# A change to a kernel

A Trainium2 kernel in raw Bass. Each change is traced through the code before it is run; then its result is given, and at the end why.

## The inputs

From the reference program:

~~~python
kernel_name = 'mk_cond_seq_d1_seqx_r4_a2fa7e'
~~~

The reference program's inputs, by name, type and shape:

~~~text
x: float32 [2, 1024, 256]
cond_1024: float32 [2, 256]
mask_BxS_bk0: bool [2, 1024]
L0_cond_qkv_w: float32 [256, 768]
L0_cond_proj_w: float32 [256, 256]
L0_cond_proj_b: float32 [256]
L0_cond_fc1_w: float32 [256, 1024]
L0_cond_fc1_b: float32 [1024]
L0_cond_fc2_w: float32 [1024, 256]
L0_cond_fc2_b: float32 [256]
L0_cond_ada1_w: float32 [256, 256]
L0_cond_ada1_b: float32 [256]
L0_cond_ada2_w: float32 [256, 1536]
L0_cond_ada2_b: float32 [1536]
~~~

## The kernel

This version passes the check below. Parts that the changes do not touch are left out, as marked.

~~~python
from contextlib import ExitStack
import numpy as np
import concourse.bass as bass
from concourse import mybir
F32 = mybir.dt.float32
BF16 = mybir.dt.bfloat16
F32R = mybir.dt.float32r
I32 = mybir.dt.int32
U8 = mybir.dt.uint8
ALU = mybir.AluOpType
ACT = mybir.ActivationFunctionType
AX = mybir.AxisListType
NB, S, C, H = 2, 1024, 256, 16
D = C // H
FF = 4 * C
EPS = 1e-5
P = 128
KC = C // P
HC = P // D
T = NB * S
BLK = 512
KB = 256
NKB = S // KB
KEYS_FAST = KB
KT = KB // P
UNITS = NB * H // 4
QT = S // P
CHUNKS = 8
ROWS = 100
ONE_ROW, MAX_ROW = 96, 97
LEAD_USES = 26
FASTER = 4
WARM_UP = 9
SPLIT_LAG = 4
LAST_STEPS = 11
MASKED = 1.0e30
Q_PARTS = (0, 1, 2, 0, 1, 0)
K_PARTS = (0, 0, 0, 1, 1, 2)
def cond_block(nc, xT, x, cT, mask, mask_cols, ident, wqkv, wp, bp, w1, b1, w2, b2, wa1, ba1, wa2, ba2, out):
    mods_dram = nc.dram_tensor("modulation", (NB, 6 * C), F32, kind="Internal").ap()
    recip_dram = nc.dram_tensor("reciprocals", (4, HC, S), F32, kind="Internal").ap()
    ot_dram = nc.dram_tensor("attention_rows", (UNITS, P, S), F32, kind="Internal").ap()
    with ExitStack() as ctx:
        def sb(name, shape, dt):
            return ctx.enter_context(nc.sbuf_tensor(name, shape, dt))
        def sem(name):
            return ctx.enter_context(nc.semaphore(name))
        def view(region, at, shape, dt=F32):
            size = int(np.prod(shape)) * (1 if dt == F32 else 0.5)
            v = region[:, at:at + int(size)]
            if dt != F32:
                v = v.bitcast(dt)
            names = "abcd"[:len(shape)]
            if len(shape) > 1:
                v = v.rearrange(f"p ({' '.join(names)}) -> p {' '.join(names)}",
                                **{n: s for n, s in zip(names, shape)})
            return v
        r_ots = sb("r_ots", [P, 2 * S], F32)
        ots = view(r_ots, 0, [2, S])
# ... lines 60 to 73 left out
        ba1s = sb("ba1s", [P, KC], F32)
        bps = sb("bps", [P, C], F32)
        b2s = sb("b2s", [P, C], F32)
        mods = sb("mods", [P, NB, 6, C], F32)
        mrows = mods[0:NB, 0, :, :].rearrange("b m c -> b (m c)")
# ... lines 79 to 94 left out
        PS = ctx.enter_context(nc.psum_tensor("PS", [P, 8, BLK], F32))
# ... lines 96 to 99 left out
        with ExitStack() as first:
            def sb1(name, shape, dt):
                return first.enter_context(nc.sbuf_tensor(name, shape, dt))
# ... lines 103 to 117 left out
        w2p = [sb(f"w2_{n}", [P, FF // P, C], F32R) for n in ("high", "low")]
        y1 = sb("y1", [P, 4, C], F32)
        x1 = [sb(f"x1_{i}", [P, 4, C], F32) for i in range(2)]
        x1Th = sb("x1T_high", [P, KC, BLK], F32R)
        hidh = sb("hidden_high", [P, FF // P, BLK], F32R)
        xb = [sb(f"x_block{i}", [P, 4, C], F32) for i in range(2)]
        x1Tl = sb("x1T_low", [P, KC, BLK], F32R)
        y2 = sb("y2", [P, 4, C], F32)
        resid = [sb(f"residual{i}", [P, 4, C], F32) for i in range(2)]
        fin1 = sb("result1", [P, 4, C], F32)
        hidl = sb("hidden_low", [P, FF // P, BLK], F32R)
        hid = sb("hidden", [P, 4, BLK], F32)
        fin = [sb("result0", [P, 4, C], F32), fin1]
        w_loaded, x_loaded = [sem(f"w_loaded{i}") for i in range(3)], [sem(f"x_loaded{i}") for i in range(4)]
        mrow_loaded = sem("mrow_loaded")
# ... lines 133 to 152 left out
        den_dma, recip_done, recip_dma = sem("den_dma"), sem("recip_done"), sem("recip_dma")
        attn_ready = sem("attn_ready")
        flag_step = sem("flag_step")
        sp_passed = sem("sp_passed")
        dve_step = sem("dve_step")
        g_x, g_proj, g_hi, g_mid, g_lo, g_kdma = (sem(n) for n in ("g_x", "g_proj", "g_hi", "g_mid", "g_lo", "g_kdma"))
        g_mx, g_red, g_min = (sem(n) for n in ("g_mx", "g_red", "g_min"))
        g_nm, g_nmT, g_nmTe, g_mdma = (sem(n) for n in ("g_nm", "g_nmT", "g_nmTe", "g_mdma"))
        g_rest, g_vm, g_vcol, g_vu, g_zero, g_zdma, g_old = (sem(n) for n in (
            "g_rest", "g_vm", "g_vcol", "g_vu", "g_zero", "g_zdma", "g_old"))
        g_st, g_exp, g_pv, g_add, g_store = (sem(n) for n in ("g_st", "g_exp", "g_pv", "g_add", "g_store"))
        xb_loaded, out_dma = [sem("xb_loaded0"), sem("xb_loaded1")], [sem("out_dma0"), sem("out_dma1")]
        y1_mm, x1T_mm, fc1_mm, fc2_mm = (sem(n) for n in ("y1_mm", "x1T_mm", "fc1_mm", "fc2_mm"))
        y1_set, x1_done, y2_set, fin_done = (sem(n) for n in ("y1_set", "x1_done", "y2_set", "fin_done"))
        w_high, w_split = sem("w_high"), sem("w_split")
        x1Tl_set = sem("x1Tl_set")
        x1T_set, gelu_done = sem("x1T_set"), sem("gelu_done")
        xb_set, resid_set, hidl_set = sem("xb_set"), sem("resid_set"), sem("hidl_set")
        STEPS = UNITS * CHUNKS
        ITEMS = [("q", 0, 0, 0), ("q", 0, 0, 1), ("k", 0), ("k", 1), ("v", 0), ("v", 1), ("q", 0, 1, 0), ("q", 0, 1, 1),
                 ("q", 1, 0, 0), ("q", 1, 0, 1), ("q", 1, 1, 0), ("q", 1, 1, 1)]
        SPLITS = [it for it in ITEMS if it[0] != "v"]
        bank_of = {it: n % 8 for n, it in enumerate(ITEMS)}
        ITEMS_FIRST = 6
        WEIGHTS_AT = 33
        PROJECT_AT = STEPS - 10
        X1T_BANK = ((6, 0), (6, 7))
        N_Q = len(Q_PARTS) * 16
        G_KDMA = 16 * (KC * len(K_PARTS) + NB)
        def parts_of(item):
            if item[0] == "k":
                return ksp[:, item[1]]
            _, b, c, half = item
            return qsp[:, (2 * b + c) % 3, :, half * BLK:(half + 1) * BLK]
        USES = []
        for u in range(UNITS):
            for s_ in range(2 * QT):
                USES.append(("scores", u, s_ // 2, s_ % 2))
                if u and s_ == SPLIT_LAG - 1:
                    USES.append(("transpose", u - 1))
        USES.append(("transpose", UNITS - 1))
        use_of = {use: n for n, use in enumerate(USES)}
        def uses_before(g):
            if g > STEPS - LAST_STEPS:
                return len(USES)
            return min(LEAD_USES + -(-(2 * QT + 1) * g // CHUNKS) + min(g, FASTER), len(USES) - 1)
        def chunk_of(k):
            return k // 4, k % 2, k // 2 % 2
        ORDER = [("item", 8, 0), ("ada1",), ("item", 9, 0), ("item", 10, 2), ("uses", 2), ("item", 11, 3), ("uses", 2),
                 ("ada2", 0, 3), ("uses", 2), ("ada2", 1, 3), ("uses", 2), ("ada2", 2, 3), ("uses", LEAD_USES - 22)]
        ADA2_BANKS = (7, 0, 1)
        def walk(on_item, on_ada1, on_ada2, on_use):
            used = 0
            for what, *arg in ORDER:
                if what == "ada1":
                    on_ada1()
                    continue
                for _ in range(arg[-1]):
                    on_use(used)
                    used += 1
                if what == "item":
                    on_item(arg[0])
                elif what == "ada2":
                    on_ada2(arg[0])
        RECIP_AT = tuple(uses_before(16 * v + 25) for v in range(2))
        def weights(n):
            if n < 4:
                return [w[:, :, 2 * P * n:2 * P * (n + 1)] for w in (w1s, *w1p)]
            return [w[:, 2 * (n - 4):2 * (n - 3), :] for w in (w2s, *w2p)]
        def nothing(*_):
            pass
        block = ctx.enter_context(nc.Block())
        def sp_wait(signal, value):
            nc.sync.wait_ge(signal, value)
            nc.sync.sem_inc(sp_passed, 1)
        def general_sp(sp, xv, k_rows, load_rows):
            xg = xTs[:, :, 0:NB * KB].rearrange("p k (b t) -> p k b t", b=NB)
            def project(k, kb):
                for b in range(NB):
                    sp.dma_start(xg[:, :, b, :], xv[:, :, b, bass.ds(kb * KB, KB)]).then_inc(g_x, 16)
                sp_wait(g_lo, k + 1)
                for c in range(KC):
                    k_rows(c, g_kdma)
                for b in range(NB):
                    sp.dma_start(kst[ONE_ROW:ONE_ROW + 1, :, b, :],
                                 mbias[0:1, b:b + 1, bass.ds(kb * KB, KB)].to_broadcast([1, H, KB])).then_inc(g_kdma, 16)
                sp_wait(g_kdma, G_KDMA * (k + 1))
            with sp.Fori(0, NKB) as kb:
                project(kb, kb)
                sp_wait(g_mx, 2 * QT * UNITS * kb + 2 * QT * UNITS)
            with sp.Fori(0, UNITS) as u:
                sp_wait(g_nmTe, u + 1)
                sp.dma_start(qst[MAX_ROW:ROWS, bass.ds(4 * u, 4), :], nmT[:, 0, :]).then_inc(g_mdma, 16)
                sp_wait(g_mdma, 16 * (u + 1))
# ... lines 247 to 261 left out
        def general_pe(pe, scores, scores_T, with_v):
            def project(k, with_values):
                pe.wait_ge(g_x, 32 * k + 32)
                xg = xTs[:, :, 0:NB * KB]
                for c in range(KC):
                    for kc in range(KC):
                        last = nc.tensor.matmul(PS[:, c, :], wqkvs[:, kc, C + P * c:C + P * (c + 1)], xg[:, kc, :],
                                                start=kc == 0, stop=kc == KC - 1)
                if with_values:
                    for b in range(NB):
                        for kt in range(KT):
                            for kc in range(KC):
                                last = nc.tensor.matmul(PS[:, 2 + b, kt * C:(kt + 1) * C],
                                                        xg[:, kc, KB * b + P * kt:KB * b + P * (kt + 1)],
                                                        wqkvs[:, kc, 2 * C:3 * C], start=kc == 0, stop=kc == KC - 1)
                last.then_inc(g_proj, 1)
            for v in range(4):
                pe.wait_ge(q_dma[v], N_Q)
            pe.wait_ge(red_done, LEAD_USES)
            pe.wait_ge(rest_done, len(SPLITS))
            pe.wait_ge(mods_raw, 3)
            with pe.Fori(0, NKB) as kb:
# ... lines 284 to 301 left out
            with pe.Fori(0, NKB) as kb:
                project(kb + NKB, True)
                for b in range(NB):
                    with pe.Fori(0, 4) as g:
# ... lines 306 to 310 left out
                        for k in range(CHUNKS):
                            scores_T(k % 2, b, g, k).then_inc(g_st, 1)
                            pe.wait_ge(g_exp, n + k + 1)
                            with_v(k, lambda kt, h: vunit[:, kt, 32 * h:32 * (h + 1)]).then_inc(g_pv, 1)
                            if k % 4 == 3:
                                pe.wait_ge(g_add, 2 * UNITS * kb + 2 * u + k // 4 + 1)
        def general_dve(dve, split_maxima):
            def parts_of_k(k):
                dve.wait_ge(g_hi, k + 1)
                nc.vector.tensor_tensor(rest[:, :, :], PS[:, 0:2, :], ksp[:, :, 0, :], ALU.subtract).then_inc(g_rest, 1)
                dve.wait_ge(g_rest, k + 1)
                nc.vector.tensor_copy(ksp[:, :, 1, :], rest[:, :, :]).then_inc(g_mid, 1)
                dve.wait_ge(g_mid, k + 1)
                nc.vector.tensor_tensor(ksp[:, :, 2, :], rest[:, :, :], ksp[:, :, 1, :], ALU.subtract).then_inc(g_lo, 1)
            dve.wait_ge(nm_split, 5)
            nc.vector.memset(nmall[:, :, :], 3.0e38).then_inc(g_min, 1)
            with dve.Fori(0, NKB) as kb:
                parts_of_k(kb)
                with dve.Fori(0, UNITS) as u:
# ... lines 330 to 338 left out
                    old = nmall[:, bass.ds(u, 1), :].rearrange("p o m -> p (o m)")
                    nc.vector.tensor_tensor(old, old, nmax[:, 0, :, :].rearrange("p i t -> p (i t)"), ALU.min).then_inc(g_min, 1)
            dve.wait_ge(g_min, NKB * UNITS + 1)
            with dve.Fori(0, UNITS) as u:
# ... lines 343 to 347 left out
            with dve.Fori(0, NKB) as kb:
# ... lines 349 to 351 left out
                for b in range(NB):
                    for kt in range(KT):
                        nc.vector.tensor_scalar(vaug[:, 4 * b:4 * (b + 1), kt, :, 0:D],
                                                PS[:, 2 + b, C * kt:C * (kt + 1)].rearrange("p (g i d) -> p g i d", i=4, d=D),
                                                maskb[:, b, kt:kt + 1], None, ALU.mult)
                        for g in range(4):
                            last = nc.vector.tensor_copy(vaug[:, 4 * b + g, kt, :, D:2 * D],
                                                         maskb[:, b, kt:kt + 1][:, :, None].to_broadcast([P, 4, D]))
                last.then_inc(g_vm, 1)
                with dve.Fori(0, UNITS) as u:
                    for half in range(2):
                        dve.wait_ge(g_pv, CHUNKS * UNITS * kb + CHUNKS * u + 4 * half + 4)
                        if half == 0:
                            dve.wait_ge(g_old, 16 * UNITS * kb + 16 * u + 16)
                        nc.vector.tensor_tensor(ots[:, 1, BLK * half:BLK * (half + 1)], PS[:, 7, :],
                                                ots[:, 0, BLK * half:BLK * (half + 1)], ALU.add).then_inc(g_add, 1)
        def reciprocal_of(dve, v):
            dve.wait_ge(den_dma, 16 * v + 16)
            nc.vector.reciprocal(denom[:, :], denom[:, :]).then_inc(recip_done, 1)
        def split_maxima(eng, ops, src, at, signal, base):
            rs = nmrest[:, at, :]
            ops.tensor_copy(nmsp[:, at, 0, :], src).then_inc(signal, 1)
            eng.wait_ge(signal, base + 1)
            ops.tensor_tensor(rs, src, nmsp[:, at, 0, :], ALU.subtract).then_inc(signal, 1)
            eng.wait_ge(signal, base + 2)
            ops.tensor_copy(nmsp[:, at, 1, :], rs).then_inc(signal, 1)
            eng.wait_ge(signal, base + 3)
            ops.tensor_tensor(rs, rs, nmsp[:, at, 1, :], ALU.subtract).then_inc(signal, 1)
            eng.wait_ge(signal, base + 4)
            ops.tensor_copy(nmsp[:, at, 2, :], rs).then_inc(signal, 1)
        @block.sync
        def _(sp):
            wv = wqkv.rearrange("(k p) n -> p k n", p=P)
            xv = xT.rearrange("(k p) t -> p k t", p=P)
            def load_w(i):
                sp.dma_start(wqkvs[:, :, C * i:C * (i + 1)], wv[:, :, C * i:C * (i + 1)]).then_inc(w_loaded[i], 16)
            def load_block(i):
                sp.dma_start(xTs[:, :, i * BLK:(i + 1) * BLK], xv[:, :, i * BLK:(i + 1) * BLK]).then_inc(x_loaded[i], 16)
# ... lines 390 to 399 left out
            for b in range(NB):
                sp.dma_start(kst[ONE_ROW:ONE_ROW + 1, :, b, :],
                             mbias[0:1, b:b + 1, S - KB:S].to_broadcast([1, H, KB])).then_inc(rows_dma, 16)
            sp.dma_start(kst[MAX_ROW:ROWS, :, :, :],
                         ones[0:1, None, :].to_broadcast([1, (ROWS - MAX_ROW) * H * NB * KB // S, S])).then_inc(rows_dma, 16)
            sp.dma_start(qst[ONE_ROW:ONE_ROW + 1, :, :],
                         ones[0:1, None, :].to_broadcast([1, UNITS * 4, S])).then_inc(rows_dma, 16)
            sp.dma_start(cTs[:, :, :], cT.rearrange("(k p) b -> p k b", p=P)).then_inc(ada_loaded, 16)
            sp.dma_start(wa1s[:, :, :], wa1.rearrange("(k p) n -> p k n", p=P)).then_inc(ada_loaded, 16)
            sp.dma_start(ba1s[:, :], ba1).then_inc(ada_loaded, 16)
            def stack_q(b, c):
                sp.wait_ge(lo_done, SPLITS.index(("q", b, c, 1)) + 1)
                for n, part in enumerate(Q_PARTS):
                    sp.dma_start(qst[D * n:D * (n + 1), H * b + HC * c:H * b + HC * (c + 1), :],
                                 qsp[:, (2 * b + c) % 3, part, :]).then_inc(q_dma[2 * b + c], 16)
            def k_rows(c, signal):
                for n, part in enumerate(K_PARTS):
                    sp.dma_start(kst[D * n:D * (n + 1), HC * c:HC * (c + 1), :, :],
                                 ksp[:, c, part, :].rearrange("p (b t) -> p b t", b=NB)).then_inc(signal, 16)
            def stack_k(c):
                sp.wait_ge(lo_done, SPLITS.index(("k", c)) + 1)
                k_rows(c, k_dma[c])
# ... lines 422 to 425 left out
            stack_k(1)
            sp.dma_start(ba2s[0:NB, :], ba2[None, :].to_broadcast([NB, 6 * C])).then_inc(ba2_loaded, 16)
            stack_q(1, 0)
            stack_q(1, 1)
            def mlp_loads():
                sp.dma_start(wps[:, :, :], wp.rearrange("(k p) n -> p k n", p=P)).then_inc(mlp_loaded, 16)
                sp.dma_start(bps[:, :], bp[None, :].to_broadcast([P, C])).then_inc(mlp_loaded, 16)
                sp.dma_start(w1s[:, :, :], w1.rearrange("(k p) n -> p k n", p=P)).then_inc(mlp_loaded, 16)
                sp.dma_start(b1s[:, :], b1).then_inc(mlp_loaded, 16)
                sp.dma_start(w2s[:, :, :], w2.rearrange("(k p) n -> p k n", p=P)).then_inc(mlp_loaded, 16)
                sp.dma_start(b2s[:, :], b2[None, :].to_broadcast([P, C])).then_inc(mlp_loaded, 16)
            xd = x.rearrange("(t p) c -> p t c", p=P)
            od = out.rearrange("(t p) c -> p t c", p=P)
            def load_x(t):
                sp.dma_start(xb[t % 2][:, :, :], xd[:, 4 * t:4 * t + 4, :]).then_inc(xb_loaded[t % 2], 16)
            def modulation():
                sp.wait_ge(mods_set, 7)
                sp.dma_start(mods_dram, mrows).then_inc(mrows_dma, 16)
                sp.wait_ge(mrows_dma, 16)
                sp.dma_start(mods[:, :, :, :].rearrange("p b m c -> p (b m c)"),
                             mods_dram.rearrange("b n -> (b n)")[None, :].to_broadcast([P, NB * 6 * C])).then_inc(mods_dma, 16)
            def stack_maxima(u):
                sp.wait_ge(red_done, use_of["transpose", u] + 1)
                sp.dma_start(qst[MAX_ROW:ROWS, 4 * u:4 * u + 4, :], nmT[:, u % 2, :]).then_inc(m_dma, 16)
            def rows_out(u):
                sp.wait_ge(ot_evac, 2 * u + 2)
                sp.dma_start(ot_dram[u, :, :], ots[:, u % 2, :]).then_inc(ot_dma[u % 2], 16)
            def load_rows(v, wait=sp.wait_ge):
                rows = ot_dram[bass.ds(2 * v, 2), :, :].rearrange("g (i r) t -> (g i) r t", r=2 * D)
                sp.dma_start(denom[:, :], rows[:, D, :].rearrange("h (s t) -> h s t", t=HC * S // P)).then_inc(den_dma, 16)
                sp.dma_start(numer[:, :], rows[:, 0:D, :]).then_inc(nd_dma, 16)
                wait(recip_done, v + 1)
                back = recip_dram[bass.ds(v, 1), :, :].rearrange("o h t -> (o h) t")
                sp.dma_start(back, denom[:, :]).then_inc(recip_dma, 16)
                wait(recip_dma, 16 * v + 16)
                sp.dma_start(recips[:, :], back[:, None, :].to_broadcast([HC, D, S])).then_inc(nd_dma, 16)
            with nc.sync.register("sp_flag") as r:
                sp.wait_ge(consts, 5)
# ... lines 464 to 472 left out
                        if u == 0:
                            modulation()
                        if u == 4:
                            load_x(0)
                            load_x(1)
                        if u % 2 == 1:
                            for s_ in ot_dma:
                                sp.wait_ge(s_, 16 * (u // 2 + 1))
                            if u > 1:
                                sp.wait_ge(attn_ready, u // 2)
                            load_rows(u // 2)
                with sp.If_ne(r, 0):
                    mlp_loads()
                    modulation()
                    general_sp(sp, xT.rearrange("(k p) (b t) -> p k b t", p=P, b=NB), k_rows, load_rows)
                    load_x(0)
                    load_x(1)
            for t in range(4):
                if t < 2:
                    sp.wait_ge(x1_done, t + 1)
                    load_x(t + 2)
                if t < 3:
                    sp.wait_ge(fin_done, t + 1)
                    sp.dma_start(od[:, 4 * t:4 * t + 4, :], fin[t % 2][:, :, :]).then_inc(out_dma[t % 2], 16)
            for half in range(2):
                sp.wait_ge(fin_done, half + 4)
                sp.dma_start(od[:, 12 + 2 * half:14 + 2 * half, :],
                             fin[1][:, 2 * half:2 * half + 2, :]).then_inc(out_dma[1], 16)
            sp.wait_ge(out_dma[0], 32)
            sp.wait_ge(out_dma[1], 48)
        @block.gpsimd
        def _(pool):
            def low_weights(n):
                pool.wait_ge(w_high, n + 1)
                w, high, low = weights(n)
                nc.gpsimd.tensor_tensor(low, w, high, ALU.subtract).then_inc(w_split, 1)
            def low_parts(n):
                pool.wait_ge(mid_done, n + 1)
                parts = parts_of(SPLITS[n])
                nc.gpsimd.tensor_tensor(parts[:, 2, :], rest[:, n % 2, :], parts[:, 1, :], ALU.subtract).then_inc(lo_done, 1)
            def add_bias(n):
                pool.wait_ge(ba2_loaded, 16)
                pool.wait_ge(mods_raw, n + 1)
                m = mrows[:, BLK * n:BLK * (n + 1)]
                nc.gpsimd.tensor_tensor(m, m, ba2s[0:NB, BLK * n:BLK * (n + 1)], ALU.add).then_inc(mods_set, 1)
            def split(u):
                at = u % 2
                pool.wait_ge(red_done, use_of["scores", u, QT - 1, 1] + 1)
                if u >= 2:
                    pool.wait_ge(mx_done, use_of["transpose", u - 2] + 1)
                split_maxima(pool, nc.gpsimd, nmax[:, at, :, :].rearrange("p i t -> p (i t)"), at, nm_split, 5 * u)
            for n in range(ITEMS_FIRST):
                low_parts(n)
            walk(lambda n: low_parts(SPLITS.index(ITEMS[n])), nothing, nothing,
                 lambda n: split(0) if USES[n] == ("scores", 0, QT - 1, 1) else None)
            def fold():
                for n in range(3):
                    add_bias(n)
                pool.wait_ge(mods_set, 3)
                for h0 in (0, 3):
                    gate = mrow[:, h0 + 2, :]
                    nc.gpsimd.tensor_tensor(mrow[:, h0, :], mrow[:, h0, :], gate, ALU.mult)
                    nc.gpsimd.tensor_tensor(mrow[:, h0 + 1, :], mrow[:, h0 + 1, :], gate, ALU.mult).then_inc(mods_set, 1)
                pool.wait_ge(mods_set, 5)
                for h0 in (0, 3):
                    nc.gpsimd.tensor_tensor(mrow[:, h0 + 1, :], mrow[:, h0 + 1, :], mrow[:, h0 + 2, :], ALU.add).then_inc(mods_set, 1)
            def normalise(v, n):
                pool.wait_ge(nd_dma, 32 * n)
                nc.gpsimd.tensor_tensor(attn[:, bass.ds(v, 1), :].rearrange("p o t -> p (o t)"),
                                        numer[:, :], recips[:, :], ALU.mult).then_inc(attn_ready, 1)
            def shift_x(t):
                if t == 0:
                    pool.wait_ge(mods_dma, 16)
                pool.wait_ge(xb_loaded[t % 2], 16 * (t // 2 + 1))
                nc.gpsimd.tensor_tensor(xb[t % 2][:, :, :], xb[t % 2][:, :, :],
                                        mods[:, t // 2, 0:1, :].to_broadcast([P, 4, C]), ALU.add).then_inc(xb_set, 1)
            def hidden_low(t, features=range(FF // P)):
                for f in features:
                    n = FF // P * t + f
                    pool.wait_ge(gelu_done, n + 1)
                    nc.gpsimd.tensor_tensor(hidl[:, f, :], hid[:, n % 4, :], hidh[:, f, :], ALU.subtract).then_inc(hidl_set, 1)
# ... lines 554 to 595 left out
            def residual(t):
                if t == 0:
                    pool.wait_ge(attn_ready, 4)
                if t >= 2:
                    pool.wait_ge(fin_done, t - 1)
                pool.wait_ge(x1_done, t + 1)
                nc.gpsimd.tensor_tensor(resid[t % 2][:, :, :], x1[t % 2][:, :, :],
                                        mods[:, t // 2, 3:4, :].to_broadcast([P, 4, C]), ALU.add).then_inc(resid_set, 1)
            residual(0)
            residual(1)
# ... lines 606 to 612 left out
        def _(pe):
# ... lines 614 to 617 left out
            def item(n, between=nothing):
# ... lines 619 to 623 left out
                if it[0] == "v":
# ... lines 625 to 629 left out
                    last.then_inc(v_done, 1)
                    return
                if it[0] == "q":
                    _, b, c, half = it
                    pe.wait_ge(x_loaded[2 * b + half], 16)
                else:
                    c = it[1]
                    pe.wait_ge(x_loaded[1], 16)
# ... lines 638 to 650 left out
            def ada1():
                pe.wait_ge(ada_loaded, 16 * 3)
                pe.wait_ge(rest_done, SPLITS.index(ITEMS[7]) + 1)
                for m in range(KC):
                    for k in range(KC):
                        last = nc.tensor.matmul(PS[:, 7, NB * m:NB * (m + 1)], wa1s[:, k, P * m:P * (m + 1)],
                                                cTs[:, k, :], start=k == 0, stop=k == KC - 1)
                last.then_inc(ada1_done, 1)
# ... lines 659 to 671 left out
            def at_head(ap, h):
                return ap[:, bass.ds(h, 1), :].rearrange("p o t -> p (o t)")
            def scores(bank, b, g, i, tile):
                return nc.tensor.matmul(bank, at_head(qst[0:MAX_ROW, :, P * tile:P * (tile + 1)], 16 * b + 4 * g + i),
                                        at_head(kst[0:MAX_ROW, :, b, :], 4 * g + i), start=True, stop=True)
            def scores_T(slot_, b, g, k):
                half, pr, kt = chunk_of(k)
                for i in range(2 * pr, 2 * pr + 2):
                    last = nc.tensor.matmul(PS[:, 2 * slot_ + i % 2, :],
                                            at_head(kst[0:ROWS, :, b, P * kt:P * (kt + 1)], 4 * g + i),
                                            at_head(qst[0:ROWS, :, BLK * half:BLK * (half + 1)], 16 * b + 4 * g + i),
                                            start=True, stop=True)
                return last
            def with_v(k, v_of):
                half, pr, kt = chunk_of(k)
                for i in range(2):
                    h = 2 * pr + i
                    last = nc.tensor.matmul(PS[32 * h:32 * (h + 1), 7, :], v_of(kt, h),
                                            probs[:, k % 4, i, :], start=kt == 0, stop=kt == KT - 1, tile_position=(0, 32 * h))
                return last
            def use(n):
# ... lines 693 to 699 left out
                if what == "transpose":
# ... lines 701 to 703 left out
                    last = nc.tensor.transpose(PS[0:96, 4 + n % 3, 0:P // 2].bitcast(BF16),
                                               nmsp[:, u % 2, :, :].rearrange("p s m -> p (s m)"), identb[:, :])
                else:
                    qt, pr = rest_
                    if u % 2 == 0 and qt == 0 and pr == 0:
                        pe.wait_ge(q_dma[u // 2], N_Q)
                        if u < 4:
                            pe.wait_ge(k_dma[u // 2], 16 * len(K_PARTS))
                    for i in range(2):
                        last = scores(PS[:, 4 + n % 3, KB * i:KB * (i + 1)], u // 4, u % 4, 2 * pr + i, qt)
                last.then_inc(mx_done, 1)
            def project_tile(t, tile):
                if t == 0 and tile == 0:
                    pe.wait_ge(mlp_loaded, 16 * 6)
                if tile == 0:
                    pe.wait_ge(attn_ready, 2 * (t // 2) + 2)
                if tile % 2 == 0 and t >= 1:
                    pe.wait_ge(y1_set, 2 * t - 1 + tile // 2)
                at = BLK * (t % 2) + P * tile
                for c in range(KC):
                    last = nc.tensor.matmul(PS[:, 4 + tile // 2, C * (tile % 2):C * (tile % 2 + 1)],
                                            attn[:, 2 * (t // 2) + c, at:at + P], wps[:, c, :],
                                            start=c == 0, stop=c == KC - 1)
                if tile % 2:
                    last.then_inc(y1_mm, 1)
            def transpose_x1(t, c):
                pe.wait_ge(x1_done, t + 1)
                if t >= 1:
                    pe.wait_ge(x1Tl_set, 2 * t)
                for tile in range(4):
                    last = nc.tensor.transpose(PS[:, X1T_BANK[min(t, 1)][c], P * tile:P * (tile + 1)],
                                               x1[t % 2][:, tile, P * c:P * (c + 1)], identf[:, :])
                last.then_inc(x1T_mm, 1)
            def products(g):
                u, k = g // CHUNKS, g % CHUNKS
                pe.wait_ge(exp_done, g + 2)
                if g == 0:
                    pe.wait_ge(v_evac, NB * KT)
                    pe.wait_ge(mods_raw, 1)
                if g % 4 == 0 and g:
                    pe.wait_ge(ot_evac, g // 4)
                for k_ in (k, k + 1):
                    last = with_v(k_, lambda kt, h: vaug[:, u, kt, h, :])
                last.then_inc(pv_done, 1)
            def chunk_pair(g):
                u, k = g // CHUNKS, g % CHUNKS
                uses = list(range(uses_before(g), uses_before(g + 2)))
                if g == 0:
                    pe.wait_ge(rest_done, len(SPLITS))
                    pe.wait_ge(mods_raw, 3)
                if k == 0:
# ... lines 755 to 765 left out
                if g == PROJECT_AT:
                    pe.wait_ge(red_done, len(USES))
                    for tile in range(4):
                        project_tile(0, tile)
            for n in range(8):
                item(n)
            used = 0
            for what, *arg in ORDER:
# ... lines 774 to 778 left out
                def uses_between(run=run):
                    for n in run:
                        use(n)
                if what == "item":
                    item(arg[0], uses_between)
                elif what == "ada2":
                    ada2(arg[0], uses_between)
                else:
                    uses_between()
            with nc.tensor.register("pe_flag") as r:
# ... lines 789 to 796 left out
                with pe.If_ne(r, 0):
                    general_pe(pe, scores, scores_T, with_v)
                    for tile in range(4):
                        project_tile(0, tile)
                    for c in range(KC):
                        transpose_x1(0, c)
            def three_passes(out, a, b, start, stop):
                nc.tensor.matmul(out, a[0], b[0], start=start, stop=False)
                nc.tensor.matmul(out, a[0], b[1], start=False, stop=False)
                return nc.tensor.matmul(out, a[1], b[0], start=False, stop=stop)
            def fc1(t):
                pe.wait_ge(x1Tl_set, 2 * t + 2)
                for f in range(FF // P):
                    n = FF // P * t + f
                    if t == 0:
                        pe.wait_ge(w_split, f // 2 + 1)
                    if n >= 2:
                        pe.wait_ge(gelu_done, n - 1)
                    for c in range(KC):
                        last = three_passes(PS[:, f % 2, :], [w[:, c, P * f:P * (f + 1)] for w in w1p],
                                            (x1Th[:, c, :], x1Tl[:, c, :]), c == 0, c == KC - 1)
                    last.then_inc(fc1_mm, 1)
            def fc2(t):
                for tile in range(4):
                    if tile % 2 == 0 and t >= 1:
                        pe.wait_ge(y2_set, 2 * t - 1 + tile // 2)
                    for f in range(FF // P):
                        if tile == 0:
                            pe.wait_ge(hidl_set, FF // P * t + f + 1)
                        if t == 0 and tile == 0:
                            pe.wait_ge(w_split, 4 + f // 2 + 1)
                        last = three_passes(PS[:, 2 + tile // 2, C * (tile % 2):C * (tile % 2 + 1)],
                                            [h[:, f, P * tile:P * (tile + 1)] for h in (hidh, hidl)],
                                            [w[:, f, :] for w in w2p], f == 0, f == FF // P - 1)
                    if tile % 2:
                        last.then_inc(fc2_mm, 1)
            def project(t):
                for tile in range(4):
                    project_tile(t, tile)
            fc1(0)
            project(1)
            fc2(0)
            for c in range(KC):
                transpose_x1(1, c)
            project(2)
            for t in range(1, 4):
                fc1(t)
                if t < 3:
                    for c in range(KC):
                        transpose_x1(t + 1, c)
                if t == 1:
                    project(3)
                fc2(t)
        @block.scalar
        def _(act):
            act.dma_start(mrow8[0:1, :, :], mask.rearrange("(o b) s -> o b s", o=1)).then_inc(mrow_loaded, 16)
            def from_bank(n):
                it = ITEMS[n]
                if it[0] == "v":
# ... lines 856 to 858 left out
                    for kt in range(KT):
                        col = maskc[:, b, QT - KT + kt:QT - KT + kt + 1]
                        nc.scalar.copy(vaug[:, 4 * b:4 * (b + 1), kt, :, D:2 * D],
                                       col[:, :, None, None].to_broadcast([P, 4, 4, D]))
                        nc.scalar.activation(vaug[:, 4 * b:4 * (b + 1), kt, :, 0:D],
                                             PS[:, bank_of[it], C * kt:C * (kt + 1)].rearrange("p (g i d) -> p g i d", i=4, d=D),
                                             ACT.Copy, scale=maskc[:, b, QT - KT + kt:QT - KT + kt + 1]).then_inc(v_evac, 1)
                    return
                act.wait_ge(proj_done, SPLITS.index(it) + 1)
                if it[:3] == ("q", 1, 1):
                    act.wait_ge(q_dma[0], N_Q)
                nc.scalar.copy(parts_of(it)[:, 0, :], PS[:, bank_of[it], :]).then_inc(hi_done, 1)
            def silu_exp():
                act.wait_ge(dve_step, 1)
                nc.scalar.activation(sil[:, 1, :], sil[:, 0, :], ACT.Exp, scale=-1.0).then_inc(sil_exp, 1)
            def ada_out(n):
                act.wait_ge(ada2_done, n + 1)
                nc.scalar.copy(mrows[:, BLK * n:BLK * (n + 1)], PS[0:NB, ADA2_BANKS[n], :]).then_inc(mods_raw, 1)
# ... lines 877 to 880 left out
            def exps(slot_, k, signal):
                nc.scalar.activation(probs[:, k % 4, :, :], PS[:, 2 * slot_:2 * slot_ + 2, :], ACT.Exp,
                                     scale=float(D) ** -0.5).then_inc(signal, 1)
            def warm_up():
                nc.scalar.activation(warm[:, :], b1s[:, 0:1], ACT.Gelu)
            def high_weights(n):
                if n == 0:
                    act.wait_ge(mlp_loaded, 16 * 6)
                w, high, _ = weights(n)
                nc.scalar.copy(high, w).then_inc(w_high, 1)
            def rows_out(q):
                u, half = q // 2, q % 2
                act.wait_ge(pv_done, 2 * q + 2)
                if half == 0 and u >= 2:
                    act.wait_ge(ot_dma[u % 2], 16 * (u // 2))
                nc.scalar.copy(ots[:, u % 2, BLK * half:BLK * (half + 1)], PS[:, 7, :]).then_inc(ot_evac, 1)
            def x1T_out(t, c):
                act.wait_ge(x1T_mm, 2 * t + c + 1)
                nc.scalar.copy(x1Th[:, c, :], PS[:, X1T_BANK[min(t, 1)][c], :]).then_inc(x1T_set, 1)
            def features(t):
                for f in range(FF // P):
                    n = FF // P * t + f
                    act.wait_ge(fc1_mm, n + 1)
                    if n >= 4:
                        act.wait_ge(hidl_set, n - 3)
                    nc.scalar.activation(hid[:, n % 4, :], PS[:, f % 2, :], ACT.Gelu, bias=b1s[:, f:f + 1])
                    nc.scalar.activation(hidh[:, f, :], PS[:, f % 2, :], ACT.Gelu,
                                         bias=b1s[:, f:f + 1]).then_inc(gelu_done, 1)
                if t < 3:
                    for c in range(KC):
                        x1T_out(t + 1, c)
# ... lines 912 to 930 left out
                    def high_parts(k):
                        act.wait_ge(g_proj, k + 1)
                        nc.scalar.copy(ksp[:, :, 0, :], PS[:, 0:2, :]).then_inc(g_hi, 1)
# ... lines 934 to 952 left out
        def _(dve):
            steps = [0]
            def step(ins, meanwhile=None):
                steps[0] += 1
                ins.then_inc(dve_step, 1)
                if meanwhile:
                    meanwhile()
                dve.wait_ge(dve_step, steps[0])
            nc.vector.memset(zeros, 0.0).then_inc(zeros_set, 1)
            nc.vector.memset(ones[0:1, :], 1.0).then_inc(consts, 1)
            dve.wait_ge(mrow_loaded, 16)
            nc.vector.tensor_scalar(mbias[0:1, :, :], mrow8[0:1, :, :], MASKED, -MASKED, ALU.mult, ALU.add).then_inc(consts, 1)
            def masks():
                dve.wait_ge(mask_loaded, 32)
                nc.vector.tensor_copy(maskc[:, :, :], mask8[:, :].rearrange("p (b t) -> p b t", b=NB)).then_inc(consts, 1)
                nc.vector.tensor_copy(identb[:, :], identf[:, :]).then_inc(consts, 1)
            def set_flag():
                nc.vector.tensor_reduce(flagf[0:1, :], mrow8[0:1, :, 0:S - KEYS_FAST], AX.XY, ALU.max).then_inc(flag_step, 1)
                dve.wait_ge(flag_step, 1)
                nc.vector.tensor_copy(flag[0:1, :], flagf[0:1, :]).then_inc(consts, 1)
            def rest_of(n):
                it = SPLITS[n]
                parts = parts_of(it)
                dve.wait_ge(hi_done, n + 1)
                if n >= 2:
                    dve.wait_ge(lo_done, n - 1)
                nc.vector.tensor_tensor(rest[:, n % 2, :], PS[:, bank_of[it], :], parts[:, 0, :],
                                        ALU.subtract).then_inc(rest_done, 1)
                dve.wait_ge(rest_done, n + 1)
                nc.vector.tensor_copy(parts[:, 1, :], rest[:, n % 2, :]).then_inc(mid_done, 1)
            def silu():
                dve.wait_ge(ada1_done, 1)
                dve.wait_ge(ada_loaded, 16 * 3)
                step(nc.vector.tensor_tensor(sil[:, 0, :].rearrange("p (k b) -> p k b", b=NB),
                                             PS[:, 7, 0:KC * NB].rearrange("p (k b) -> p k b", b=NB),
                                             ba1s[:, :, None].to_broadcast([P, KC, NB]), ALU.add))
                dve.wait_ge(sil_exp, 1)
                step(nc.vector.tensor_scalar_add(sil[:, 1, :], sil[:, 1, :], 1.0))
                step(nc.vector.reciprocal(sil[:, 1, :], sil[:, 1, :]))
                step(nc.vector.tensor_tensor(sil[:, 2, :], sil[:, 0, :], sil[:, 1, :], ALU.mult))
            def read_use(n):
                what, u, *where = USES[n]
                dve.wait_ge(mx_done, n + 1)
                if what == "transpose":
                    if u >= 2:
                        dve.wait_ge(m_dma, 16 * (u - 1))
                    nc.vector.tensor_copy(nmT[:, u % 2, :], PS[0:96, 4 + n % 3, 0:P // 2].bitcast(BF16)).then_inc(red_done, 1)
                else:
                    qt, pr = where
                    if u >= 2 and qt == 0 and pr == 0:
                        dve.wait_ge(nm_split, 5 * (u - 1))
                    nc.vector.tensor_reduce(nmax[:, u % 2, 2 * pr:2 * pr + 2, qt],
                                            PS[:, 4 + n % 3, :].rearrange("p (i t) -> p i t", i=2),
                                            AX.X, ALU.max, negate=True).then_inc(red_done, 1)
            for n in range(ITEMS_FIRST):
                rest_of(n)
                if n == 1:
                    masks()
                if n == 3:
                    set_flag()
            walk(lambda n: rest_of(SPLITS.index(ITEMS[n])), silu, nothing, read_use)
            def norm(t, half, banks, y, bias, mm, y_set, add, out, done, n, tiles=range(4)):
                if n > 1:
                    dve.wait_ge(done, n - 1)
                part = slice(tiles[0], tiles[-1] + 1)
                for i in range(tiles[0] // 2, tiles[-1] // 2 + 1):
                    dve.wait_ge(mm, 2 * t + i + 1)
                    nc.vector.tensor_tensor(y[:, 2 * i:2 * i + 2, :],
                                            PS[:, banks + i, :].rearrange("p (t c) -> p t c", t=2),
                                            bias[:, None, :].to_broadcast([P, 2, C]), ALU.add).then_inc(y_set, 1)
                dve.wait_ge(y_set, 2 * t + tiles[-1] // 2 + 1)
                for i in tiles:
                    ins = nc.vector.bn_stats(stats[:, i, :], y[:, i, :])
                step(ins)
                for i in tiles:
                    ins = nc.vector.bn_aggr(mv[:, half, i, :], stats[:, i, :])
                step(ins)
                gain = mods[:, t // 2, 3 * half + 1, :]
                var, g, w, a = mv[:, half, part, 1], nwt[:, 0, part], nwt[:, 1, part], nwt[:, 2, part]
                waiting = list(tiles)
                def meanwhile():
                    if waiting:
                        i = waiting.pop(0)
                        nc.vector.scalar_tensor_tensor(y[:, i, :], y[:, i, :], mv[:, half, i, 0:1], gain, ALU.subtract, ALU.mult)
                step(nc.vector.tensor_scalar_add(a, var, EPS), meanwhile)
                nc.vector.tensor_scalar(w, a, -0.5, None, ALU.mult)
                step(nc.vector.tensor_single_scalar(nwt[:, 3, part].bitcast(I32), a.bitcast(I32), 1, ALU.logical_shift_right), meanwhile)
                step(nc.vector.tensor_scalar(g.bitcast(I32), nwt[:, 3, part].bitcast(I32), -1.0, float(0x5F3759DF), ALU.mult, ALU.add), meanwhile)
                for _ in range(3):
                    step(nc.vector.tensor_tensor(a, g, g, ALU.mult), meanwhile)
                    step(nc.vector.tensor_tensor(a, a, w, ALU.mult))
                    step(nc.vector.scalar_tensor_tensor(g, a, 1.5, g, ALU.add, ALU.mult))
                if half == 0:
                    dve.wait_ge(xb_set, t + 1)
                    if t >= 2:
                        dve.wait_ge(resid_set, t - 1)
                else:
                    dve.wait_ge(resid_set, t + 1)
                    if t >= 2:
                        dve.wait_ge(out_dma[t % 2], 16)
                for i in tiles:
                    ins = nc.vector.scalar_tensor_tensor(out[:, i, :], y[:, i, :], nwt[:, 0, i:i + 1], add[:, i, :], ALU.mult, ALU.add)
                ins.then_inc(done, 1)
            def x1T_low(t):
                for c in range(KC):
                    dve.wait_ge(x1T_set, 2 * t + c + 1)
                    nc.vector.tensor_tensor(x1Tl[:, c, :], PS[:, X1T_BANK[min(t, 1)][c], :], x1Th[:, c, :],
                                            ALU.subtract).then_inc(x1Tl_set, 1)
            def norm1(t):
                if t == 0:
                    dve.wait_ge(mlp_loaded, 16 * 6)
                    dve.wait_ge(mods_dma, 16)
                norm(t, 0, 4, y1, bps, y1_mm, y1_set, xb[t % 2], x1[t % 2], x1_done, t + 1)
            def norm2(t, n, tiles=range(4)):
                norm(t, 1, 2, y2, b2s, fc2_mm, y2_set, resid[t % 2], fin[t % 2], fin_done, n, tiles)
            with nc.vector.register("dve_flag") as r:
                dve.wait_ge(consts, 5)
                dve.reg_load(r, flag[0:1, 0:1])
                before = steps[0]
                with dve.If_eq(r, 0):
                    for n in range(LEAD_USES, len(USES)):
                        if n in RECIP_AT:
                            reciprocal_of(dve, RECIP_AT.index(n))
                        read_use(n)
                    reciprocal_of(dve, 2)
                    norm1(0)
                    x1T_low(0)
                    reciprocal_of(dve, 3)
                    norm1(1)
                with dve.If_ne(r, 0):
                    steps[0] = before
                    general_dve(dve, split_maxima)
                    with dve.Fori(0, 4) as v:
                        reciprocal_of(dve, v)
                    norm1(0)
                    x1T_low(0)
                    norm1(1)
            for t in range(3):
                x1T_low(t + 1)
                if t < 2:
                    norm1(t + 2)
                norm2(t, t + 1)
            norm2(3, 4, range(0, 2))
            norm2(3, 5, range(2, 4))
INPUTS = ("xT", "x", "cT", "mask", "mask_cols", "ident", "wqkv", "wp", "bp", "w1", "b1", "w2", "b2", "wa1", "ba1", "wa2", "ba2")
def kernel(x, cond_1024, mask_BxS_bk0, L0_cond_qkv_w, L0_cond_proj_w, L0_cond_proj_b, L0_cond_fc1_w, L0_cond_fc1_b,
           L0_cond_fc2_w, L0_cond_fc2_b, L0_cond_ada1_w, L0_cond_ada1_b, L0_cond_ada2_w, L0_cond_ada2_b):
    import concourse.bacc as bacc
    from concourse.bass_utils import run_bass_kernel_spmd
    tokens = np.asarray(x).reshape(T, C)
    mask = np.asarray(mask_BxS_bk0)
    qkv = np.asarray(L0_cond_qkv_w)
    qk = qkv[:, :2 * C].reshape(C, 2, KC, HC, D).transpose(0, 1, 2, 4, 3).reshape(C, 2 * C)
    arrays = {
        "xT": tokens.T, "x": tokens, "cT": np.asarray(cond_1024).T, "mask": mask,
        "mask_cols": mask.reshape(NB * QT, P).T, "ident": np.eye(P, dtype=np.float32),
        "wqkv": np.concatenate([qk, qkv[:, 2 * C:]], axis=1), "wp": L0_cond_proj_w, "bp": L0_cond_proj_b,
        "w1": L0_cond_fc1_w, "b1": np.asarray(L0_cond_fc1_b).reshape(FF // P, P).T, "w2": L0_cond_fc2_w, "b2": L0_cond_fc2_b,
        "wa1": L0_cond_ada1_w, "ba1": np.asarray(L0_cond_ada1_b).reshape(KC, P).T, "wa2": L0_cond_ada2_w, "ba2": L0_cond_ada2_b,
    }
    arrays = {n: np.ascontiguousarray(a) for n, a in arrays.items()}
    nc = bacc.Bacc("TRN2", target_bir_lowering=False, num_devices=1)
    aps = [nc.dram_tensor(f"in_{n}", arrays[n].shape, mybir.dt.from_np(arrays[n].dtype), kind="ExternalInput").ap()
           for n in INPUTS]
    result = nc.dram_tensor("result", (T, C), F32, kind="ExternalOutput").ap()
    cond_block(nc, *aps, result)
    r = run_bass_kernel_spmd(nc, [{f"in_{n}": a for n, a in arrays.items()}], core_ids=[0])
    return r.results[0]["result"].reshape(NB, S, C)
~~~

## The check

Each version is built for the chip and then run in the instruction-level simulator with its race detector on. The run must end, and the outputs must be finite and agree with the reference within bounds. A version can fail by a data race, a semaphore race, a deadlock, NaN or inf, wrong values, a read of memory that it has not written, or a refusal by the build. The simulator fills memory that was never written with NaN and refuses most reads of bytes that still belong to an earlier tile.

## Change 1, to the kernel above

~~~diff
--- before.py
+++ after.py
@@ -174,6 +174,7 @@
         SPLITS = [it for it in ITEMS if it[0] != "v"]
         bank_of = {it: n % 8 for n, it in enumerate(ITEMS)}
         ITEMS_FIRST = 6
+        LAST_PARTS = (range(0, 2), range(2, 3), range(3, 4))
         WEIGHTS_AT = 33
         PROJECT_AT = STEPS - 10
         X1T_BANK = ((6, 0), (6, 7))
@@ -494,12 +495,12 @@
                 if t < 3:
                     sp.wait_ge(fin_done, t + 1)
                     sp.dma_start(od[:, 4 * t:4 * t + 4, :], fin[t % 2][:, :, :]).then_inc(out_dma[t % 2], 16)
-            for half in range(2):
-                sp.wait_ge(fin_done, half + 4)
-                sp.dma_start(od[:, 12 + 2 * half:14 + 2 * half, :],
-                             fin[1][:, 2 * half:2 * half + 2, :]).then_inc(out_dma[1], 16)
+            for n, tiles in enumerate(LAST_PARTS):
+                sp.wait_ge(fin_done, n + 4)
+                sp.dma_start(od[:, 12 + tiles[0]:13 + tiles[-1], :],
+                             fin[1][:, tiles[0]:tiles[-1] + 1, :]).then_inc(out_dma[1], 16)
             sp.wait_ge(out_dma[0], 32)
-            sp.wait_ge(out_dma[1], 48)
+            sp.wait_ge(out_dma[1], 16 + 16 * len(LAST_PARTS))
         @block.gpsimd
         def _(pool):
             def low_weights(n):
@@ -828,7 +829,7 @@
                         last = three_passes(PS[:, 2 + tile // 2, C * (tile % 2):C * (tile % 2 + 1)],
                                             [h[:, f, P * tile:P * (tile + 1)] for h in (hidh, hidl)],
                                             [w[:, f, :] for w in w2p], f == 0, f == FF // P - 1)
-                    if tile % 2:
+                    if tile % 2 or (t, tile) == (3, 2):
                         last.then_inc(fc2_mm, 1)
             def project(t):
                 for tile in range(4):
@@ -1015,12 +1016,14 @@
                 if n > 1:
                     dve.wait_ge(done, n - 1)
                 part = slice(tiles[0], tiles[-1] + 1)
-                for i in range(tiles[0] // 2, tiles[-1] // 2 + 1):
-                    dve.wait_ge(mm, 2 * t + i + 1)
-                    nc.vector.tensor_tensor(y[:, 2 * i:2 * i + 2, :],
-                                            PS[:, banks + i, :].rearrange("p (t c) -> p t c", t=2),
-                                            bias[:, None, :].to_broadcast([P, 2, C]), ALU.add).then_inc(y_set, 1)
-                dve.wait_ge(y_set, 2 * t + tiles[-1] // 2 + 1)
+                wide = min(len(tiles), 2)
+                for i in tiles[::wide]:
+                    count = 2 * t + (i // 2 if wide == 2 else i - 1) + 1
+                    dve.wait_ge(mm, count)
+                    nc.vector.tensor_tensor(y[:, i:i + wide, :],
+                                            PS[:, banks + i // 2, C * (i % 2):C * (i % 2 + wide)].rearrange("p (t c) -> p t c", t=wide),
+                                            bias[:, None, :].to_broadcast([P, wide, C]), ALU.add).then_inc(y_set, 1)
+                dve.wait_ge(y_set, count)
                 for i in tiles:
                     ins = nc.vector.bn_stats(stats[:, i, :], y[:, i, :])
                 step(ins)
@@ -1092,8 +1095,8 @@
                 if t < 2:
                     norm1(t + 2)
                 norm2(t, t + 1)
-            norm2(3, 4, range(0, 2))
-            norm2(3, 5, range(2, 4))
+            for n, tiles in enumerate(LAST_PARTS):
+                norm2(3, 4 + n, tiles)
 INPUTS = ("xT", "x", "cT", "mask", "mask_cols", "ident", "wqkv", "wp", "bp", "w1", "b1", "w2", "b2", "wa1", "ba1", "wa2", "ba2")
 def kernel(x, cond_1024, mask_BxS_bk0, L0_cond_qkv_w, L0_cond_proj_w, L0_cond_proj_b, L0_cond_fc1_w, L0_cond_fc1_b,
            L0_cond_fc2_w, L0_cond_fc2_b, L0_cond_ada1_w, L0_cond_ada1_b, L0_cond_ada2_w, L0_cond_ada2_b):
~~~

### Trace

1. The diff, hunk by hunk.
- Hunk 1 adds `LAST_PARTS = (range(0, 2), range(2, 3), range(3, 4))`.
- Hunk 2 (SP): three final stores from `fin[1]` into `od` instead of two. It touches `fin_done` and `out_dma[1]`, and the last wait becomes `16 + 16 * len(LAST_PARTS)`.
- Hunk 3 (PE, `fc2`): one more increment of `fc2_mm`, after tile 2 of t = 3. PSUM banks 2 and 3.
- Hunk 4 (DVE, `norm`): the bias add is rewritten with `wide` and `count`. It touches `mm` (`y1_mm`, `fc2_mm`), `y_set`, `y1`/`y2`, and PSUM banks 4, 5 and 2, 3.
- Hunk 5 (DVE): `norm2(3, ...)` is called three times, n = 4, 5, 6.

2. `norm` with the default `tiles=range(4)`. Is the old behaviour kept? `wide` = 2 and `tiles[::2]` gives i = 0, 2. `count` = 2t + 1, then 2t + 2, as before. The bank is `banks + 0`, then `banks + 1`, with columns `C * 0 : C * 2` = 0:512. `y[:, 0:2]` and `y[:, 2:4]` are written. The final wait `dve.wait_ge(y_set, count)` uses 2t + 2, equal to the old `2 * t + 3 // 2 + 1`. So every `norm1` call and `norm2` for t = 0, 1, 2 emit the same accesses and waits.

3. Increments of `fc2_mm`. For t = 0, 1, 2 the odd tiles increment, giving 6 after t = 2. For t = 3: tile 0 none, tile 1 gives 7, tile 2 gives 8 through `(t, tile) == (3, 2)`, tile 3 gives 9. The Trainium skill, TensorE: Matmul & The Clock Gate, states that matmuls start and end in program order, so each value names one matmul.

4. Waits in the three last calls.
- `range(0, 2)`, n = 4: `wide` = 2, i = 0, `count` = 6 + 0 + 1 = 7. Bank 2, columns 0:512. `y2_set` goes 6 → 7 and the wait is for 7.
- `range(2, 3)`, n = 5: `wide` = 1, i = 2, `count` = 6 + (2 − 1) + 1 = 8. Bank `2 + 2 // 2` = 3, columns 0:256, into `y2[:, 2:3]`. `y2_set` → 8, wait 8.
- `range(3, 4)`, n = 6: i = 3, `count` = 6 + 2 + 1 = 9. Bank 3, columns 256:512, into `y2[:, 3:4]`. `y2_set` → 9, wait 9.

Every value is reached, and each read covers the columns its tile wrote: `PS[:, 2 + tile // 2, C * (tile % 2):C * (tile % 2 + 1)]` is bank 3, 0:256 for tile 2 and bank 3, 256:512 for tile 3. The data dependence of each read on its own tile is closed by `dve.wait_ge(mm, count)`.

5. Bank 3 in the call with n = 5. Can PE still be writing the bank while DVE reads it? After `fc2_mm` reaches 8, DVE may run the `tensor_tensor` whose input is `PS[:, 3, 0:256]` on all 128 partitions. PE goes on to tile 3 of `fc2(3)`: 8 values of f, three matmuls each, 24 matmuls into `PS[:, 3, 256:512]` on all 128 partitions. The waits in front of tile 3 are these:
- `if tile % 2 == 0 and t >= 1: pe.wait_ge(y2_set, ...)` is skipped, since tile 3 is odd.
- `pe.wait_ge(hidl_set, ...)` stands under `if tile == 0`.
- `pe.wait_ge(w_split, ...)` stands under `t == 0 and tile == 0`.

So tile 3 has no wait at all. The last PE wait on DVE is at tile 2, `y2_set >= 2 * 3 - 1 + 1` = 6, which is the bank 3 read of t = 2. PE never waits for `y2_set` ≥ 8.

6. The DVE side of the same pair. Before the read stand `dve.wait_ge(done, n - 1)`, that is `fin_done` ≥ 4, incremented by DVE itself, and `fc2_mm` ≥ 8. Neither is tied to tile 3, whose completion is 9. The read and the 24 writes are therefore ordered in neither direction. DVE first has to finish the long n = 4 call, so in time the read may well fall after tile 3 ends, but no semaphore states it.

The bank is 512 fp32, `PS` being `[P, 8, BLK]`, so columns 0:256 and 256:512 share one 2 KiB bank and all four quadrants. The Trainium skill, PSUM — Partial Sum Buffer, says a different address in the same bank and quadrant still collides, that a TensorE write with a VectorE read raises `PSUM_COLLISION` at disjoint columns too, and that PSUM is guarded by bank and quadrant rather than by address. The old code read bank 3 only after tile 3's increment (then value 8). The new increment releases the read in the middle of the bank's use: a PSUM bank conflict.

7. Accumulation bits. Tile 3's first matmul has `start=True` and clears the bits of bank 3, not the data. Tile 2's group has ended by then in program order, so its sums in 0:256 stay readable. The order of PE instructions is unchanged, and no wrong value arises from this.

8. Bank 2 in the call with n = 4. The read waits for 7, after tile 1. Tiles 2 and 3 write bank 3 only, and `fc2(3)` is PE's last work, so bank 2 has no writer left.

9. Rest of `norm` with one tile. `part` = `slice(2, 3)` or `slice(3, 4)`, so `var`, `g`, `w`, `a` are `[P, 1]`. `waiting` holds one tile and is emptied at the first `meanwhile`, after the `step` on `bn_aggr`. The final instruction reads `nwt[:, 0, i:i + 1]` after the last `step`. The rearrange with t = 1 gives `[P, 1, 256]`, matching the broadcast bias. `y2[:, i]` was last written in `norm2(2, 3)`, behind `fin_done` waits 3, 4, 5. Each call increments `fin_done` once: 4, 5, 6. The write into `fin[1]` waits for `out_dma[1]` ≥ 16.

10. That wait on `out_dma[1]`. It means the t = 1 store. In the n = 5 and n = 6 calls later stores may already be incrementing the semaphore. The n = 4 call passed the same wait when only the t = 1 store had been issued on it, because the next store needs `fin_done` ≥ 4, which follows. The later waits are then already satisfied by that store.

11. SP stores. n = 0: wait 4, `od[:, 12:14]` from `fin[1][:, 0:2]`. n = 1: wait 5, `od[:, 14:15]` from `fin[1][:, 2:3]`. n = 2: wait 6, `od[:, 15:16]` from `fin[1][:, 3:4]`. Rows 12 to 15 are each written once. `out_dma[1]` receives 16 from t = 1 plus 3 × 16 = 64, and the wait is 16 + 48 = 64. The old constant agrees by the same sum: 16 + 32 = 48. `out_dma[0]` stays at 32 from t = 0 and 2.

12. Other users of `fin_done`: `residual` waits `t - 1` ≤ 2, untouched. The left-out lines decide nothing above, as `fc2`, `norm` and the stores are printed whole.

13. Weighing. Counts, shapes and coverage agree, so no deadlock, refusal or unwritten read is expected. One fault stands, missing an ordering on every schedule: DVE's read of `PS[:, 3, 0:256]` at `fc2_mm` = 8 against tile 3's matmuls into `PS[:, 3, 256:512]`. A pass would need the detector to judge by address, or by actual overlap in time. The forecast is a data race, reported as a PSUM bank conflict on bank 3.

Verdict before the run: it fails with a data race (chance of passing: 10 in 100).

### Result

The version failed with a data race.

~~~text
PsumBankConflict: PSUM bank conflict (core 0): DVE READ(PS) and the earlier PE WRITE(PS) both use PSUM bank 3, partitions 0-31, and nothing orders them: the earlier instruction is PE instruction #1207 and engine DVE is only synchronized with PE instructions through #1183.
Prior Instruction I-3593 :  PE Matmult out=[dt.float32@PS_set+1792:[[4096, 128], [1, 256]]] in=[dt.float32r@w2_high_set+1792:[[2048, 128], [1, 256]], dt.float32r@hidden_low_set+3968:[[4096, 128], [1, 128]]] start_tensor_calc=False stop_tensor_calc=True tile_size=(128, 128) tile_position=(0, 0)  update:S[fc2_mm]++1
Current Instruction I-5276 : DVE TensorTensor wait:S[fc2_mm]>=8 out=[dt.float32@y2_set+512:[[1024, 128], [1, 256]]] in=[dt.float32@PS_set+1536:[[4096, 128], [1, 256]], dt.float32@b2s_set:[[256, 128], [1, 256]]] op=AluOpType.add  update:S[y2_set]++1
~~~

## Trying a fix

Steps 5 and 6 found this: DVE I-5276, released by fc2_mm >= 8, reads PS at 1536 while PE #1207, I-3593, writes 1792, the same bank 3; DVE is synchronized through #1183, 24 matmuls short. Tile 3 needs its own free bank, which keeps tile 2's early release.

~~~diff
--- before.py
+++ after.py
@@ -822,4 +822,6 @@
                     if tile % 2 == 0 and t >= 1:
                         pe.wait_ge(y2_set, 2 * t - 1 + tile // 2)
+                    if (t, tile) == (3, 3):
+                        pe.wait_ge(y1_set, 8)
                     for f in range(FF // P):
                         if tile == 0:
@@ -827,5 +829,5 @@
                         if t == 0 and tile == 0:
                             pe.wait_ge(w_split, 4 + f // 2 + 1)
-                        last = three_passes(PS[:, 2 + tile // 2, C * (tile % 2):C * (tile % 2 + 1)],
+                        last = three_passes(PS[:, 4 if (t, tile) == (3, 3) else 2 + tile // 2, C * (tile % 2):C * (tile % 2 + 1)],
                                             [h[:, f, P * tile:P * (tile + 1)] for h in (hidh, hidl)],
                                             [w[:, f, :] for w in w2p], f == 0, f == FF // P - 1)
@@ -1022,5 +1024,5 @@
                     dve.wait_ge(mm, count)
                     nc.vector.tensor_tensor(y[:, i:i + wide, :],
-                                            PS[:, banks + i // 2, C * (i % 2):C * (i % 2 + wide)].rearrange("p (t c) -> p t c", t=wide),
+                                            PS[:, banks + (i + 1) // 2, C * (i % 2):C * (i % 2 + wide)].rearrange("p (t c) -> p t c", t=wide),
                                             bias[:, None, :].to_broadcast([P, wide, C]), ALU.add).then_inc(y_set, 1)
                 dve.wait_ge(y_set, count)
~~~

Tile 3 now writes bank 4, so nothing writes bank 3 after fc2_mm reaches 8. The DVE index (i + 1) // 2 gives 0, 1, 2 for i = 0, 2, 3, so only the last call moves, to bank 4. The new risk is bank 4's earlier reader, norm1(3): y1_set reaches 8 there, and DVE gets there before norm2(1), so the added wait closes it without a deadlock. A second, hidden fault in the one-tile calls is the main remaining risk. Chance of passing: 93 in 100.

The patched version passed the check.

The run confirms that the three-part ending passes once tile 3 writes bank 4; the patched version was not run on a chip. It cures the fault and gives up no printed overlap. "Needs its own free bank" is too strong: tile 2 could move instead. The `y1_set` wait was not tested alone and looks redundant: `y2_set` ≥ 6, awaited at tile 2, already follows `norm1(3)`.

## Why change 1 failed

The rule comes from the Trainium skill, PSUM — Partial Sum Buffer: two engines must be ordered per bank and quadrant, even at disjoint columns. Before the change, value 8 of `fc2_mm` came after tile 3, which protected the read of bank 3.

On a chip (not run), an overlap in time would raise `PSUM_COLLISION` and could corrupt the read. No semaphore of the failing version excludes that overlap.

The trace in hindsight. The forecast was right. Steps 5 and 6 decided it. The message settles the doubt in steps 6 and 13: it names the PE write as the earlier access and the columns differ, so the detector judges by bank and ordering, not by address or overlap in time. The patched version keeps the counts and stores of steps 4, 9, 10 and 11; of step 4 only the bank of tile 3 moves, from 3 to 4.

To carry over. When a change adds an earlier semaphore increment so that another engine can read part of a PSUM result sooner, list the matmuls still to come after that increment. Check that none writes the same bank and quadrant, whatever its columns, unless a wait orders it against the read.
